# A change to a kernel

A Trainium2 kernel in raw Bass. Each change is traced through the code before it is run; then its result is given, and at the end why.

## The inputs

The reference program's inputs, by name, type and shape:

~~~text
L0_attn_emb: float32 [8, 512, 256]
L0_attn_W1: float32 [256, 256]
L0_attn_W2: float32 [256, 256]
L0_attn_W3: float32 [256, 256]
L0_attn_Wo: float32 [256, 256]
L0_ffn_gate_w: float32 [2, 256]
L0_ffn_w1: float32 [2, 256, 1024]
L0_ffn_b1: float32 [2, 1024]
L0_ffn_w2: float32 [2, 1024, 256]
L0_ffn_b2: float32 [2, 256]
L0_ffn_sw1: float32 [256, 1024]
L0_ffn_sb1: float32 [1024]
L0_ffn_sw2: float32 [1024, 256]
L0_ffn_sb2: float32 [256]
L1_attn_Wq: float32 [256, 1024]
L1_attn_Wk: float32 [256, 256]
L1_attn_Wv: float32 [256, 256]
L1_attn_Wo: float32 [1024, 256]
L1_ffn_w_gate: float32 [704, 256]
L1_ffn_w_up: float32 [704, 256]
L1_ffn_w_down: float32 [256, 704]
~~~

## The kernel

This version passes the check below. Parts that the changes do not touch are left out, as marked.

~~~python
import concourse.bass as bass
from concourse import mybir
from contextlib import ExitStack
F32 = mybir.dt.float32
F32R = mybir.dt.float32r
ALU = mybir.AluOpType
ACT = mybir.ActivationFunctionType
AX = mybir.AxisListType
UPTO = 6
P = 128
NBATCH, SEQ, D = 8, 512, 256
TT = SEQ // P
KD = D // P
HID = 1024
HJ = HID // P
NEXP = 3
STEPS = NEXP * HJ
LAG = 2
NH = LAG + 1
EPS = 1e-5
INTER, BLK = 704, 16
RW = 88
CH = INTER // 2
KI = [(0, 128), (128, 128), (256, 128), (384, 128), (512, 96), (608, 96)]
XB, HB, WB = TT * D // BLK, INTER // BLK, INTER // RW * D // BLK
STEP = 2.0 ** 22
H1, KV1, D1 = 16, 4, 64
QT1 = SEQ // P
S1 = H1 * QT1
TL1 = 9
WQKV = (H1 + 2 * KV1) * D1
FLAT1 = KV1 + H1 // 2
H0, D0 = 8, 32
# ... lines 34 to 40 stand in the diff
        n *= d
    flat = arena[:, start:start + n]
    if len(dims) == 1:
        return flat
    names = "abcd"[:len(dims)]
    return flat.rearrange(f"p ({' '.join(names)}) -> p {' '.join(names)}", **dict(zip(names, dims)))
class Layout:
    def __init__(self, arena, start, end):
        self.arena, self.at, self.end = arena, start, end
    def take(self, *dims):
        n = 1
        for d in dims:
            n *= d
        view = arena_view(self.arena, self.at, *dims)
        self.at += n
        assert self.at <= self.end, (self.at, self.end)
        return view
def macaron(nc, emb, l0, ffn0, l1, ffn1, tables, out):
    with ExitStack() as ctx:
        def sb(name, shape, dt):
            return ctx.enter_context(nc.sbuf_tensor(name, shape, dt))
        x = sb("x", [P, NBATCH * TT, D], F32)
        ident = sb("ident", [P, P], F32)
        half_neg = sb("half_neg", [P, TT], F32)
        ln_stats = sb("ln_stats", [P, TT, 6], F32)
# ... lines 66 to 72 left out
        R_ELEMS, F_ELEMS = 32128, 12416
        rounded = sb("rounded", [P, R_ELEMS], F32R)
        plain = sb("plain", [P, F_ELEMS], F32)
        psum = ctx.enter_context(nc.psum_tensor("psum", [P, 8, 512], F32))
        common = {n: ctx.enter_context(nc.semaphore(n)) for n in ("consts", "x_in", "out")}
        LN_SEMS = "ln_stat ln_mv ln_var ln_rstd xn"
        def ln_moments(dve, S, b):
            for t in range(TT):
                last = nc.vector.bn_stats(ln_stats[:, t, :], x[:, b * TT + t, :])
            last.then_inc(S["ln_stat"], 1)
            dve.wait_ge(S["ln_stat"], b + 1)
            nc.vector.tensor_copy(ln_mean[:, :], ln_stats[:, :, 1])
            for t in range(TT):
                last = nc.vector.bn_aggr(ln_mv[:, t, :], ln_stats[:, t, :])
            last.then_inc(S["ln_mv"], 1)
            dve.wait_ge(S["ln_mv"], b + 1)
            nc.vector.tensor_scalar(ln_var[:, :], ln_mv[:, :, 1], EPS, None, ALU.add).then_inc(S["ln_var"], 1)
        def ln_normalise(dve, S, b, xn, xn_free):
            dve.wait_ge(S["ln_rstd"], b + 1)
            xn_free(dve, b)
            for t in range(TT):
                last = nc.vector.tensor_scalar(xn[:, t, :], x[:, b * TT + t, :], ln_mv[:, t, 0:1],
                                               ln_rstd[:, t:t + 1], ALU.subtract, ALU.mult)
            last.then_inc(S["xn"], 1)
        def ln_vector(dve, S, b, xn, xn_free):
            ln_moments(dve, S, b)
            ln_normalise(dve, S, b, xn, xn_free)
# ... lines 100 to 102 left out
        def matmul3(out_, w_hi, w_lo, v_hi, v_lo, start, stop):
            nc.tensor.matmul(out_, w_hi, v_hi, start=start, stop=False)
            nc.tensor.matmul(out_, w_hi, v_lo, start=False, stop=False)
            return nc.tensor.matmul(out_, w_lo, v_hi, start=False, stop=stop)
        class Routed:
            R = Layout(rounded, 0, R_ELEMS)
            F = Layout(plain, 0, F_ELEMS)
# ... lines 110 to 112 left out
            xT_hi, xT_lo = R.take(KD, SEQ), R.take(KD, SEQ)
            h_hi, h_lo = R.take(NH, SEQ), R.take(NH, SEQ)
            raw = F.take(2, KD * HID)
            rows = F.take(P)
            xn = F.take(TT, D)
# ... lines 118 to 122 left out
            xT_ps = psum[:, 4:6, :]
            yT_ps = psum[:, 6:8, :].rearrange("p a (t d) -> p (a t) d", d=D)
            SEMS = ("rows raw0 raw1 w_hi w_lo cols gate_d gate_hi gate_lo " + LN_SEMS +
                    " xT_ps xT_hi xT_lo gate_ps mask h_ps h_masked h_hi h_lo l2 y_sb yT_ps x_new")
        NW = 2 * NEXP
        def routed_sync(sp, S):
# ... lines 129 to 136 left out
            for c in range(NW):
                e, second = c // 2, c % 2
                w = (w2 if second else w1)[e] if e < 2 else (sw2 if second else sw1)
                dst = Routed.raw[:, c % 2, :].rearrange("p (k n) -> p k n", n=D if second else HID)
# ... lines 141 to 143 left out
        def routed_weight(c):
            e = c // 2
            flat = (lambda v: v.rearrange("p a b -> p (a b)"))
# ... lines 147 to 149 left out
        def routed_scalar(act, S):
            R_ = Routed
            def xT_hi(b):
                act.wait_ge(S["xT_ps"], b + 1)
                act.wait_ge(S["h_ps"], STEPS * b)
                for k in range(KD):
                    nc.scalar.activation(R_.xT_hi[:, k, :], R_.xT_ps[:, k, :], ACT.Copy).then_inc(S["xT_hi"], 1)
# ... lines 157 to 160 left out
            def batch(b, final):
                for s in range(STEPS):
                    if s < 2 * HJ:
                        act.wait_ge(S["h_masked"], 2 * HJ * b + s + 1)
                        src = R_.h_masked[:, s % 2, :]
                    else:
                        act.wait_ge(S["h_ps"], STEPS * b + s + 1)
                        src = R_.h_ps[:, s % 2, :]
                    act.wait_ge(S["h_lo"], STEPS * b + max(s - 1, 0))
                    act.wait_ge(S["l2"], STEPS * b + max(s - NH + 1, 0))
                    nc.scalar.activation(R_.h_full[:, s % 2, :], src, ACT.Relu, bias=bias_t[:, s:s + 1])
                    nc.scalar.activation(R_.h_hi[:, s % NH, :], src, ACT.Relu,
                                         bias=bias_t[:, s:s + 1]).then_inc(S["h_hi"], 1)
                if not final:
                    xT_hi(b + 1)
                act.wait_ge(S["l2"], STEPS * (b + 1))
                act.wait_ge(S["yT_ps"], b)
                for k in range(KD):
                    nc.scalar.activation(R_.y_sb[:, k, :], R_.y_ps[:, k, :], ACT.Identity,
                                         bias=y_bias[:, k:k + 1], scale=0.5).then_inc(S["y_sb"], 1)
# ... lines 181 to 185 left out
            def batch(b):
                ln_gpsimd(pool, S, b)
# ... lines 188 to 190 left out
        def routed_vector(dve, S):
            R_ = Routed
# ... lines 193 to 211 left out
            def xn_free(eng, b):
                eng.wait_ge(S["xT_ps"], b)
            def xT_lo(b):
                for k in range(KD):
                    dve.wait_ge(S["xT_hi"], KD * b + k + 1)
                    nc.vector.tensor_tensor(R_.xT_lo[:, k, :], R_.xT_ps[:, k, :], R_.xT_hi[:, k, :].bitcast(F32),
                                            ALU.subtract).then_inc(S["xT_lo"], 1)
            ln_vector(dve, S, 0, R_.xn, xn_free)
            xT_lo(0)
            def batch(b, final):
# ... lines 222 to 241 left out
                for h in range(2):
                    xs = x[:, bass.ds(b * TT + 2 * h, 2), :]
                    nc.vector.tensor_tensor(xs, xs, R_.yT_ps[:, 2 * h:2 * h + 2, :],
                                            ALU.add).then_inc(S["x_new"], 1)
# ... lines 246 to 249 left out
        def routed_tensor(pe, S):
            R_ = Routed
            pe.wait_ge(S["rows"], 5 * 16)
            nc.tensor.transpose(psum[:, 0, 0:34], R_.rows[0:34, :], ident[0:34, 0:34]).then_inc(S["cols"], 1)
            def transpose_x(b):
                pe.wait_ge(S["xn"], b + 1)
                pe.wait_ge(S["mask"], b)
                for k in range(KD):
                    for t in range(TT):
                        last = nc.tensor.transpose(R_.xT_ps[:, k, t * P:(t + 1) * P],
                                                   R_.xn[:, t, k * P:(k + 1) * P], ident[:, :])
                last.then_inc(S["xT_ps"], 1)
            transpose_x(0)
            pe.wait_ge(S["gate_lo"], 1)
            pe.wait_ge(S["w_lo"], NW)
            def layer1(b, s):
# ... lines 266 to 272 left out
                for k in range(KD):
                    cols = slice(j * P, (j + 1) * P)
# ... lines 275 to 277 left out
            def layer2(b, s):
                e, j = s // HJ, s % HJ
                pe.wait_ge(S["h_lo"], STEPS * b + s + 1)
                for k in range(KD):
                    cols = slice(k * P, (k + 1) * P)
# ... lines 283 to 285 left out
            def batch(b, final):
                pe.wait_ge(S["xT_lo"], KD * (b + 1))
                for k in range(KD):
                    last = matmul3(R_.xT_ps[:, 0, :], R_.gate_hi[:, k, :], R_.gate_lo[:, k, :],
                                   R_.xT_hi[:, k, :], R_.xT_lo[:, k, :], k == 0, k == KD - 1)
                last.then_inc(S["gate_ps"], 1)
                for s in range(STEPS + LAG):
                    if s < STEPS:
                        layer1(b, s)
                    if s >= LAG:
                        layer2(b, s - LAG)
                    if s == 12 and not final:
                        transpose_x(b + 1)
                pe.wait_ge(S["y_sb"], KD * (b + 1))
                pe.wait_ge(S["x_new"], 2 * b)
                for t in range(TT):
                    for k in range(KD):
                        last = nc.tensor.transpose(R_.yT_ps[:, t, k * P:(k + 1) * P],
                                                   R_.y_sb[:, k, t * P:(t + 1) * P], ident[:, :])
                last.then_inc(S["yT_ps"], 1)
            batch(0, False)
            with pe.Fori(1, NBATCH - 1) as b:
                batch(b, False)
            batch(NBATCH - 1, True)
        class Attn0:
            R = Layout(rounded, 0, R_ELEMS)
            F = Layout(plain, 0, F_ELEMS)
            wqk_hi, wqk_lo = R.take(KD, 2 * D), R.take(KD, 2 * D)
            wv_hi, wv_lo = R.take(KD, D), R.take(KD, D)
# ... lines 315 to 320 stand in the diff
            pT_hi, pT_lo = R.take(QT0, SEQ), R.take(QT0, SEQ)
            on_hi, on_lo = R.take(QT0, D), R.take(QT0, D)
# ... lines 323 to 383 stand in the diff
                act.wait_ge(S["w_ps"], i + 1)
                nc.scalar.activation(dst, psum[:, i, :].rearrange("p (k n) -> p k n", k=KD),
                                     ACT.Copy).then_inc(S["w_hi"], 1)
            for j in range(QT0):
# ... lines 388 to 407 stand in the diff
                        h, i = divmod(e, QT0)
                        act.wait_ge(S["neg_max"], S0 * b + e + 1)
                        if i == 0:
                            act.wait_ge(S["pT_ps"], S0 * b + max(e - QT0, 0))
                        nc.scalar.activation(A.prob[:, h % 2, i, :], A.s_ps[:, e % 2, :], ACT.Exp,
                                             bias=A.neg_max[:, e:e + 1],
                                             accum_out=A.row_sum[:, i * H0 + h:i * H0 + h + 1]
                                             ).then_inc(S["prob"], 1)
                    if 0 <= t < S0:
                        act.wait_ge(S["pT_ps"], S0 * b + t + 1)
                        act.wait_ge(S["av"], S0 * b + max(t - QT0 + 1, 0))
                        nc.scalar.activation(A.pT_hi[:, t % QT0, :], A.pT_ps[:, t % 2, :],
                                             ACT.Copy).then_inc(S["pT_hi"], 1)
                    h, i = divmod(t - 2, QT0)
                    if i == QT0 - 1 and h >= 0:
                        act.wait_ge(S["av"], S0 * b + QT0 * (h + 1))
# ... lines 424 to 439 stand in the diff
            dve.wait_ge(S["zero"], 1)
            for e in range(2):
                for j in range(QT0):
                    for half in range(2):
                        for c2 in range(2):
                            src = A.raw[:, 3, e, :].rearrange("p (t c) -> p c t", c=8)[:, 2 * j + c2]
# ... lines 446 to 451 stand in the diff
                dve.wait_ge(S["w_hi"], i + 1)
                nc.vector.tensor_tensor(lo, psum[:, i, :].rearrange("p (k n) -> p k n", k=KD), hi.bitcast(F32),
                                        ALU.subtract).then_inc(S["w_lo"], 1)
            for j in range(QT0):
# ... lines 456 to 492 stand in the diff
                        dve.wait_ge(S["s_ps"], S0 * b + g + 1)
                        nc.vector.tensor_reduce(A.neg_max[:, g:g + 1], A.s_ps[:, g % 2, :], AX.X, ALU.max,
                                                negate=True).then_inc(S["neg_max"], 1)
                    if 0 <= t < S0:
                        dve.wait_ge(S["pT_hi"], S0 * b + t + 1)
# ... lines 498 to 532 stand in the diff
            for i in range(3):
                for k in range(KD):
                    for t in range(2):
                        last = nc.tensor.transpose(psum[:, i, k * D + t * P:k * D + (t + 1) * P],
                                                   A.raw[:, i, t, k * P:(k + 1) * P], ident[:, :])
                last.then_inc(S["w_ps"], 1)
            pe.wait_ge(S["sel"], 1)
            for j in range(QT0):
                for half in range(2):
                    for e in range(2):
                        last = nc.tensor.transpose(psum[:, 3 + j, half * D + e * P:half * D + (e + 1) * P],
# ... lines 544 to 578 stand in the diff
                        h, i = divmod(g, QT0)
                        pe.wait_ge(S["prob"], S0 * b + max(g - 1, 0))
                        nc.tensor.matmul(A.s_ps[:, g % 2, :], A.q[:, h, i * P:(i + 1) * P], A.k[:, h, :],
                                         start=True, stop=True).then_inc(S["s_ps"], 1)
                    if 0 <= t < S0:
                        h, i = divmod(t, QT0)
                        pe.wait_ge(S["prob"], S0 * b + QT0 * (h + 1))
                        pe.wait_ge(S["pT_lo"], S0 * b + max(t - 1, 0))
                        for j in range(QT0):
                            last = nc.tensor.transpose(A.pT_ps[:, t % 2, j * P:(j + 1) * P],
                                                       A.prob[:, h % 2, j, i * P:(i + 1) * P], ident[:, :])
                        last.then_inc(S["pT_ps"], 1)
                    if 0 <= a < S0:
                        h, i = divmod(a, QT0)
                        if i == 0:
                            pe.wait_ge(S["o_sb"], H0 * b + max(h - 1, 0))
                        pe.wait_ge(S["pT_lo"], S0 * b + a + 1)
                        for n, part in enumerate((A.pT_hi, A.pT_lo)):
# ... lines 597 to 622 stand in the diff
            wg_hi, wg_lo = R.take(KD, 2 * INTER), R.take(KD, 2 * INTER)
            wd_hi, wd_lo = R.take(len(KI), D), R.take(len(KI), D)
            xT_hi, xT_lo = R.take(TT, KD, P), R.take(TT, KD, P)
            hT_hi, hT_lo = R.take(2, len(KI) * P), R.take(2, len(KI) * P)
            xn = F.take(TT, D)
            x_abs = F.take(TT, D)
            xv = F.take(2, D)
            silu = F.take(2, INTER)
            h = F.take(2, INTER)
            h_abs = F.take(2, INTER)
            hv = F.take(2, INTER)
            x_amax, x_scale, x_inv = F.take(XB), F.take(XB), F.take(XB)
            x_back = F.take(XB)
            h_amax, h_scale, h_inv = F.take(HB), F.take(HB), F.take(HB)
            h_back = F.take(2, HB)
            W = Layout(plain, 0, F_ELEMS)
            raw_g, raw_u = W.take(INTER // RW, D), W.take(INTER // RW, D)
            raw_d = W.take(2, INTER)
            raw_abs = W.take(INTER // RW * D)
            w_amax, w_scale = W.take(WB), W.take(WB)
            w_inv, w_back = W.take(WB), W.take(WB)
            g_ps = psum[:, 0:4, 0:CH]
            hT_ps = psum[:, 4:6, :].rearrange("p a n -> p (a n)")
            y_ps = psum[:, 6, 0:D]
            xT_ps = psum[:, 7, 0:KD * P]
            SEMS = ("raw wq w_abs wv w_ps w_hi w_lo " + LN_SEMS + " xq x_abs xv xT_ps xT_hi xT_lo g_ps u_ps silu"
# ... lines 649 to 652 left out
        def quantise_scale(dve, sem, n, v, amax, scale, inv, back):
            nc.vector.tensor_reduce(amax, blocks(v), AX.X, ALU.max, apply_absolute_value=True).then_inc(sem, 1)
            dve.wait_ge(sem, n + 1)
            nc.vector.tensor_scalar(scale, amax, 1.0 / 6.0, 1e-12, ALU.mult, ALU.max).then_inc(sem, 1)
            dve.wait_ge(sem, n + 2)
            nc.vector.reciprocal(inv, scale).then_inc(sem, 1)
# ... lines 659 to 661 left out
            nc.vector.scalar_tensor_tensor(blocks(v), blocks(v), (1.0 - 2.0 ** -22) / STEP, wide, ALU.mult,
                                           ALU.mult).then_inc(sem, 1)
        def quantise_round(dve, sem, n, v, size):
            nc.vector.scalar_tensor_tensor(v, size, 1.5, v, ALU.max, ALU.add).then_inc(sem, 1)
            dve.wait_ge(sem, n + 5)
            nc.vector.scalar_tensor_tensor(v, size, 1.5, v, ALU.max, ALU.subtract).then_inc(sem, 1)
# ... lines 668 to 670 left out
        def fp4_weights():
            F_ = Fp4
            flat = (lambda v: v.rearrange("p a b -> p (a b)"))
            return [flat(F_.raw_g)[0:RW], flat(F_.raw_u)[0:RW], F_.raw_d[:, 0, :], F_.raw_d[:, 1, :]]
        def fp4_sync(sp, S):
            F_ = Fp4
            wg, wu, wd = ffn1
            sp.dma_start(F_.raw_g[0:RW], wg.rearrange("(t p) d -> p t d", p=RW)).then_inc(S["raw"], 16)
            sp.dma_start(F_.raw_u[0:RW], wu.rearrange("(t p) d -> p t d", p=RW)).then_inc(S["raw"], 16)
            sp.dma_start(F_.raw_d, wd.rearrange("(t p) n -> p t n", p=P)).then_inc(S["raw"], 16)
        def fp4_scalar(act, S):
            F_ = Fp4
# ... lines 683 to 686 left out
            for n in range(8):
                act.wait_ge(S["w_ps"], n + 1)
                nc.scalar.activation(fp4_wg(F_.wg_hi, n), psum[:, n, 0:CH], ACT.Copy).then_inc(S["w_hi"], 1)
            for n in range(3):
                act.wait_ge(S["w_ps"], 9 + n)
# ... lines 692 to 697 left out
            def xT_hi(g, slot):
                act.wait_ge(S["xT_ps"], g + 1)
                nc.scalar.activation(F_.xT_hi[:, slot], F_.xT_ps.rearrange("p (k n) -> p k n", k=KD),
                                     ACT.Copy).then_inc(S["xT_hi"], 1)
# ... lines 702 to 733 left out
        def fp4_wg(w, n):
            matrix, k, half = n // 4, n // 2 % 2, n % 2
            at = matrix * INTER + half * CH
            return w[:, k, at:at + CH]
        def fp4_gpsimd(pool, S):
            F_ = Fp4
# ... lines 740 to 757 left out
        def fp4_vector(dve, S):
            F_ = Fp4
# ... lines 760 to 781 left out
            def prepare_x(b):
                ln_vector(dve, S, b, F_.xn, lambda eng, b: None)
                dve.wait_ge(S["xn"], b + 1)
                xn = F_.xn.rearrange("p t d -> p (t d)")
# ... lines 786 to 788 left out
            def xT_lo(g, slot):
                dve.wait_ge(S["xT_hi"], g + 1)
                nc.vector.tensor_tensor(F_.xT_lo[:, slot], F_.xT_ps.rearrange("p (k n) -> p k n", k=KD),
                                        F_.xT_hi[:, slot].bitcast(F32), ALU.subtract).then_inc(S["xT_lo"], 1)
# ... lines 793 to 799 left out
            def add_y(g):
                dve.wait_ge(S["y_ps"], g + 1)
                xs = x[:, g, :]
                nc.vector.scalar_tensor_tensor(xs, F_.y_ps, 0.5, xs, ALU.mult, ALU.add).then_inc(S["x_new"], 1)
# ... lines 804 to 843 left out
        def fp4_tensor(pe, S):
            F_ = Fp4
            for n in range(8):
                matrix, k, half = n // 4, n // 2 % 2, n % 2
                pe.wait_ge(S["wv"], matrix + 1)
                raw = (F_.raw_g, F_.raw_u)[matrix]
# ... lines 850 to 854 left out
            for n in range(3):
                pe.wait_ge(S["w_lo"], n + 1)
                for i in range(2):
                    at, k = KI[2 * n + i]
# ... lines 859 to 863 left out
            def transpose_x(g, slot):
                pe.wait_ge(S["xv"], g + 1)
                pe.wait_ge(S["xT_lo"], g)
                for k in range(KD):
                    last = nc.tensor.transpose(F_.xT_ps[:, k * P:(k + 1) * P], F_.xv[:, slot % 2, k * P:(k + 1) * P],
                                               ident[:, :])
                last.then_inc(S["xT_ps"], 1)
            def gate_up(g, slot):
                pe.wait_ge(S["xT_lo"], g + 1)
                for c in range(4):
# ... lines 874 to 877 left out
                    cols = slice(c * CH, (c + 1) * CH)
# ... lines 879 to 890 left out
            def down(g, q):
                pe.wait_ge(S["hT_lo"], g + 1)
                pe.wait_ge(S["x_new"], g)
                for i, (at, k) in enumerate(KI):
                    cols = slice(i * P, (i + 1) * P)
# ... lines 896 to 920 left out
        class Attn1:
            R = Layout(rounded, 0, R_ELEMS)
            F = Layout(plain, 0, F_ELEMS)
            w_hi, w_lo = R.take(KD, WQKV), R.take(KD, WQKV)
            wo_hi, wo_lo = R.take(H1, D), R.take(H1, D)
# ... lines 926 to 930 left out
            pT_hi, pT_lo = pT[:, 0], pT[:, 1]
            xT = pT.rearrange("p a b c -> p (a b c)").rearrange("p (a b c) -> p a b c", a=2, b=KD)
            xT_hi, xT_lo = xT[:, 0], xT[:, 1]
            xn = F.take(TT, D)
            cos = F.take(TT, 2, D1 // 2)
            sin = F.take(TT, 2, D1)
            row_sum, r_sum, neg_max = F.take(3 * QT1), F.take(3 * QT1), F.take(3 * QT1)
            prob_at = F.at
            prob = F.take(3, QT1, SEQ)
            by_cos, by_sin = F.take(D + D1 * H1), F.take(D + D1 * H1)
            y_sb = by_cos[:, 0:KD * SEQ].rearrange("p (k n) -> p k n", k=KD)
            G = Layout(plain, prob_at, F_ELEMS)
            roped = G.take(TT, 2 * D + D1 * H1)
            G = Layout(plain, prob_at, F_ELEMS)
# ... lines 945 to 968 left out
            def batch(b, final):
                for h in range(H1):
                    if h == 2 and not final:
                        ln_gpsimd(pool, S, b + 1)
                    pool.wait_ge(S["r_sum"], H1 * b + h + 1)
                    for j in range(QT1):
                        pr = A.prob[:, h % 3, j, :]
                        at = QT1 * (h % 3) + j
                        nc.gpsimd.tensor_tensor(pr, pr, A.r_sum[:, at:at + 1].to_broadcast([P, SEQ]),
                                                ALU.mult).then_inc(S["norm"], 1)
# ... lines 979 to 1036 left out
            nc.vector.tensor_tensor(A.w_lo, A.raw, A.w_hi.bitcast(F32), ALU.subtract).then_inc(S["w_lo"], 1)
            dve.wait_ge(S["w_hi"], 2)
            nc.vector.tensor_tensor(A.wo_lo, A.raw_o, A.wo_hi.bitcast(F32), ALU.subtract).then_inc(S["w_lo"], 1)
# ... lines 1040 to 1120 left out
                    nc.vector.tensor_tensor(xs, xs, A.yT_ps[:, 2 * h:2 * h + 2, :], ALU.add).then_inc(S["x_new"], 1)
# ... lines 1122 to 1259 left out
    cos = np.repeat(np.cos(angle), 2, axis=-1).reshape(P, D)
    sin = np.stack((-np.sin(angle), np.sin(angle)), axis=-1).reshape(P, D)
    scale = H0 ** -0.5
    inv1 = (1.0 / np.float32(10000.0) ** (np.arange(0, D1, 2, dtype=np.float32) / np.float32(D1))).astype(np.float32)
    tokens = (np.arange(TT)[None, :] * P + np.arange(P)[:, None]).astype(np.float32)
# ... lines 1265 to 1267 left out
    both = (lambda a: np.stack((a * D1 ** -0.5, a), 2).astype(np.float32))
# ... lines 1269 to 1289 left out
~~~

## The check

Each version is built for the chip and then run in the instruction-level simulator with its race detector on. The run must end, and the outputs must be finite and agree with the reference within bounds. A version can fail by a data race, a semaphore race, a deadlock, NaN or inf, wrong values, a read of memory that it has not written, or a refusal by the build. The simulator fills memory that was never written with NaN and refuses most reads of bytes that still belong to an earlier tile. The race detector takes semaphore waits and drains, with what follows from them, as order. Queue order serves between TensorE's matmuls and transposes, except in the row-tile case below; on another engine it does not order a compute instruction's write after an earlier compute instruction's read, whatever the distance. It also counts as data races, when nothing orders them, two engines on one PSUM bank and 32-partition quadrant, reads included; two matmuls from different row tiles of one tiling mode into one bank and quadrant; and two Pool instructions in which different Q7 cores both read or both write the same 16 partitions, the cores being counted from each operand's start partition. A wait on an engine's compute instruction covers its earlier compute instructions. Most reads of SBUF or PSUM bytes last written under another tensor's name are refused, padding included.

## Change 1, to the kernel above

~~~diff
--- before.py
+++ after.py
@@ -34,7 +34,7 @@
 QT0 = SEQ // P
 S0 = H0 * QT0
 TL0 = 5
-STACK0 = 16 * 2 * 4 * 4 * 2
+NSTACK0 = 2 * 8
 def arena_view(arena, start, *dims):
     n = 1
     for d in dims:
@@ -315,6 +315,7 @@
             wo_hi, wo_lo = R.take(QT0, 2, D), R.take(QT0, 2, D)
             xT_hi, xT_lo = R.take(KD, SEQ), R.take(KD, SEQ)
             flat_hi, flat_lo = R.take(4, SEQ), R.take(4, SEQ)
+            pick = R.take(4, 4, P)
             q = R.take(H0, SEQ)
             k = R.take(H0, SEQ)
             v = R.take(H0, QT0, 2 * D0)
@@ -323,61 +324,55 @@
             prob = F.take(2, QT0, SEQ)
             xn = F.take(TT, D)
             roped = F.take(TT, 2 * D)
-            by_cos, by_sin = F.take(2, 2 * D), F.take(2, 2 * D)
+            by_cos, by_sin = F.take(2 * D), F.take(2 * D)
             cos, sin = F.take(2 * D), F.take(2 * D)
             o_sb = F.take(2, SEQ)
             o_all = F.take(QT0, D)
             row_sum, neg_max, r_sum = F.take(QT0 * H0), F.take(QT0 * H0), F.take(QT0 * H0)
             raw = prob[:, 0].rearrange("p a (t d) -> p a t d", d=D)
             wo_sel = prob[:, 1].rearrange("p a (b c) -> p (a b) c", c=P)
-            xT_ps = psum[:, 0:2, :]
-            qk_ps = psum[:, 2:4, :]
-            v_ps = psum[:, 4:8, 0:D]
+            oT_ps = psum[:, 0, 0:QT0 * P].rearrange("p (j n) -> p j n", n=P)
+            early_ps = psum[:, 1, :]
+            mix_ps = psum[:, 0:2, :]
             s_ps = psum[:, 2:4, :]
             pT_ps = psum[:, 4:6, :]
+            v_ps = psum[:, 4:6, :].rearrange("p a (b d) -> p (a b) d", d=D)
             o_ps = psum[0:2 * D0, 6:8, :]
-            oT_ps = psum[:, 0:2, 0:QT0 * P].rearrange("p b (j n) -> p b j n", n=P)
-            mix_ps = psum[:, 0:2, :]
-            SEMS = ("raw tables sel zero w_ps w_hi w_lo " + LN_SEMS + " xT_ps xT_hi xT_lo qk_ps rope_t roped v_ps v_hi"
-                    " v_lo flat_ps flat_hi flat_lo stack s_ps neg_max prob pT_ps pT_hi pT_lo av o_sb oT_ps o_red"
-                    " r_sum on on_hi on_lo mix_ps x_new")
+            flat_ps = (2, 3, 6, 7)
+            stack_ps = (4, 5, 2, 3)
+            SEMS = ("raw tables sel zero w_ps w_hi w_lo pick " + LN_SEMS + " xT_ps xT_hi xT_lo qk_ps qk_sb rope_t roped"
+                    " v_ps v_hi v_lo flat_ps flat_hi flat_lo stack_ps stack_act stack_dve s_ps neg_max prob pT_ps"
+                    " pT_hi pT_lo av o_sb oT_ps o_red r_sum on on_hi on_lo mix_ps x_new")
+            MOMENTS, NORMALISE, X_T, PROJECT = 1, 4, (7, 10), (13, 17, 21, 25)
         def attn0_sync(sp, S):
             A = Attn0
             for i, w in enumerate(l0):
                 sp.dma_start(A.raw[:, i], w.rearrange("(t p) d -> p t d", p=P)).then_inc(S["raw"], 16)
             sp.dma_start(A.cos, tables[0]).then_inc(S["tables"], 16)
             sp.dma_start(A.sin, tables[1]).then_inc(S["tables"], 16)
-            def batch(b):
-                sp.wait_ge(S["s_ps"], S0 * b)
-                for qk, stack, parts in ((0, A.q, (A.flat_hi, A.flat_hi, A.flat_lo, A.flat_lo)),
-                                         (1, A.k, (A.flat_hi, A.flat_lo, A.flat_hi, A.flat_lo))):
-                    sp.wait_ge(S["flat_lo"], 4 * b + 2 * qk + 2)
-                    for quarter, flat in enumerate(parts):
-                        for c in range(4):
-                            dst = stack[32 * quarter:32 * quarter + 32].rearrange(
-                                "p h (a c t) -> p c a h t", a=2, c=4)[:, c]
-                            src = flat[32 * c:32 * c + 32, 2 * qk:2 * qk + 2, :].rearrange(
-                                "p a (h t) -> p a h t", h=H0)
-                            for a in range(2):
-                                sp.dma_start(dst[:, a].bitcast(F32), src[:, a].bitcast(F32)).then_inc(S["stack"], 16)
-            batch(0)
-            with sp.Fori(1, NBATCH) as b:
-                batch(b)
         def attn0_gpsimd(pool, S):
             A = Attn0
             nc.gpsimd.memset(A.wo_sel, 0.0)
             nc.gpsimd.memset(A.o_sb, 0.0).then_inc(S["zero"], 1)
-            def batch(b):
+            pool.wait_ge(S["tables"], 2 * 16)
+            def early(b):
                 ln_gpsimd(pool, S, b)
+                sin = A.sin.rearrange("p (n a) -> p n a", a=2)
+                by_sin = A.by_sin.rearrange("p (n a) -> p n a", a=2)
                 for t in range(TT):
-                    pool.wait_ge(S["rope_t"], 2 * (TT * b + t + 1))
-                    if t == 0:
-                        pool.wait_ge(S["flat_ps"], 4 * b)
-                    nc.gpsimd.tensor_tensor(A.roped[:, t, :], A.by_cos[:, t % 2, :], A.by_sin[:, t % 2, :],
-                                            ALU.add).then_inc(S["roped"], 1)
-            batch(0)
+                    qk = A.roped[:, t, :]
+                    pair = qk.rearrange("p (n a) -> p n a", a=2)
+                    pool.wait_ge(S["qk_sb"], TT * b + t + 1)
+                    pool.wait_ge(S["roped"], TT * b + t)
+                    nc.gpsimd.tensor_tensor(A.by_cos, qk, A.cos, ALU.mult)
+                    nc.gpsimd.tensor_tensor(by_sin[:, :, 0], pair[:, :, 1], sin[:, :, 0], ALU.mult)
+                    nc.gpsimd.tensor_tensor(by_sin[:, :, 1], pair[:, :, 0], sin[:, :, 1],
+                                            ALU.mult).then_inc(S["rope_t"], 1)
+                    pool.wait_ge(S["rope_t"], TT * b + t + 1)
+                    nc.gpsimd.tensor_tensor(qk, A.by_cos, A.by_sin, ALU.add).then_inc(S["roped"], 1)
+            early(0)
             with pool.Fori(1, NBATCH) as b:
-                batch(b)
+                early(b)
         def attn0_scalar(act, S):
             A = Attn0
             for i, dst in enumerate((A.wqk_hi[:, :, 0:D], A.wqk_hi[:, :, D:2 * D], A.wv_hi)):
@@ -388,20 +383,36 @@
                 act.wait_ge(S["w_ps"], 4 + j)
                 nc.scalar.activation(A.wo_hi[:, j], psum[:, 3 + j, :].rearrange("p (a n) -> p a n", a=2),
                                      ACT.Copy).then_inc(S["w_hi"], 1)
-            def batch(b):
-                act.wait_ge(S["xT_ps"], b + 1)
-                for k in range(KD):
-                    nc.scalar.activation(A.xT_hi[:, k, :], A.xT_ps[:, k, :], ACT.Copy).then_inc(S["xT_hi"], 1)
+            def xT_hi(b, k):
+                act.wait_ge(S["xT_ps"], KD * b + k + 1)
+                act.wait_ge(S["v_ps"], TT * b)
+                nc.scalar.activation(A.xT_hi[:, k, :], A.early_ps, ACT.Copy).then_inc(S["xT_hi"], 1)
+            def qk_sb(b, t):
+                act.wait_ge(S["qk_ps"], TT * b + t + 1)
+                act.wait_ge(S["flat_ps"], 4 * b)
+                nc.scalar.activation(A.roped[:, t, :], A.early_ps, ACT.Copy).then_inc(S["qk_sb"], 1)
+            for k in range(KD):
+                xT_hi(0, k)
+            for t in range(TT):
+                qk_sb(0, t)
+            def batch(b, first, final):
                 act.wait_ge(S["av"], S0 * b)
                 for t in range(TT):
                     act.wait_ge(S["v_ps"], TT * b + t + 1)
                     for dst, src in v_moves(A.v, A.v_ps, t):
                         last = nc.scalar.activation(dst[:, :, 0:D0], src, ACT.Copy)
                     last.then_inc(S["v_hi"], 1)
-                act.wait_ge(S["stack"], STACK0 * b)
+                if not first:
+                    act.wait_ge(S["on"], b)
+                    nc.scalar.activation(A.on_hi[:, :, :], A.o_all[:, :, :], ACT.Copy).then_inc(S["on_hi"], 1)
                 for g in range(4):
                     act.wait_ge(S["flat_ps"], 4 * b + g + 1)
-                    nc.scalar.activation(A.flat_hi[:, g, :], psum[:, g, :], ACT.Copy).then_inc(S["flat_hi"], 1)
+                    nc.scalar.activation(A.flat_hi[:, g, :], psum[:, A.flat_ps[g], :],
+                                         ACT.Copy).then_inc(S["flat_hi"], 1)
+                for n in range(0, NSTACK0, 2):
+                    act.wait_ge(S["stack_ps"], NSTACK0 * b + n + 1)
+                    dst, src = stack_move(n)
+                    nc.scalar.activation(dst, src, ACT.Copy).then_inc(S["stack_act"], 1)
                 for g in range(S0 + TL0 + 3):
                     e, t = g - 1, g - TL0 - 1
                     if 0 <= e < S0:
@@ -424,16 +435,26 @@
                         act.wait_ge(S["oT_ps"], H0 * b + max(h - 1, 0))
                         nc.scalar.activation(A.o_sb[0:2 * D0, h % 2, :], A.o_ps[:, h % 2, :],
                                              ACT.Copy).then_inc(S["o_sb"], 1)
-                act.wait_ge(S["on"], b + 1)
-                nc.scalar.activation(A.on_hi[:, :, :], A.o_all[:, :, :], ACT.Copy).then_inc(S["on_hi"], 1)
-            batch(0)
-            with act.Fori(1, NBATCH) as b:
-                batch(b)
+                    if not final:
+                        if g - 1 in A.X_T:
+                            xT_hi(b + 1, A.X_T.index(g - 1))
+                        if g - 1 in A.PROJECT:
+                            qk_sb(b + 1, A.PROJECT.index(g - 1))
+            batch(0, True, False)
+            with act.Fori(1, NBATCH - 1) as b:
+                batch(b, False, False)
+            batch(NBATCH - 1, False, True)
+            act.wait_ge(S["on"], NBATCH)
+            nc.scalar.activation(A.on_hi[:, :, :], A.o_all[:, :, :], ACT.Copy).then_inc(S["on_hi"], 1)
         def v_moves(v, ps, t):
             for hp in range(2):
                 for c2 in range(2):
                     src = ps[64 * hp:64 * hp + 64, t, :].rearrange("p (a c d) -> p c a d", c=2, d=D0)[:, c2]
                     yield v[64 * c2:64 * c2 + 64, 2 * t + hp], src
+        def stack_move(n):
+            to = (Attn0.q, Attn0.k)[n // 8]
+            tokens = slice(n % 8 * (SEQ // 8), (n % 8 + 1) * (SEQ // 8))
+            return to[:, :, tokens], psum[:, Attn0.stack_ps[n % 4], :].rearrange("p (h t) -> p h t", h=H0)
         def attn0_vector(dve, S):
             A = Attn0
             dve.wait_ge(S["raw"], 4 * 16)
@@ -446,6 +467,13 @@
                             at = 64 * c2 + 32 * half
                             last = nc.vector.tensor_copy(A.wo_sel[:, (2 * j + half) * 2 + e, at:at + 32], src)
             last.then_inc(S["sel"], 1)
+            ln_moments(dve, S, 0)
+            for kind, quarters in enumerate(((0, 1), (2, 3), (0, 2), (1, 3))):
+                for at in range(4):
+                    last = nc.vector.tensor_scalar(A.pick[:, kind, :, D0 * at:D0 * (at + 1)],
+                                                   ident[:, :].rearrange("p (c d) -> p c d", d=D0),
+                                                   1.0 if at in quarters else 0.0, None, ALU.mult)
+            last.then_inc(S["pick"], 1)
             for i, (lo, hi) in enumerate(((A.wqk_lo[:, :, 0:D], A.wqk_hi[:, :, 0:D]),
                                           (A.wqk_lo[:, :, D:2 * D], A.wqk_hi[:, :, D:2 * D]),
                                           (A.wv_lo, A.wv_hi))):
@@ -456,37 +484,50 @@
                 dve.wait_ge(S["w_hi"], 4 + j)
                 nc.vector.tensor_tensor(A.wo_lo[:, j], psum[:, 3 + j, :].rearrange("p (a n) -> p a n", a=2),
                                         A.wo_hi[:, j].bitcast(F32), ALU.subtract).then_inc(S["w_lo"], 1)
-            dve.wait_ge(S["tables"], 2 * 16)
             def xn_free(eng, b):
-                eng.wait_ge(S["xT_ps"], b)
-            ln_vector(dve, S, 0, A.xn, xn_free)
-            def batch(b, final):
-                for k in range(KD):
-                    dve.wait_ge(S["xT_hi"], KD * b + k + 1)
-                    nc.vector.tensor_tensor(A.xT_lo[:, k, :], A.xT_ps[:, k, :], A.xT_hi[:, k, :].bitcast(F32),
-                                            ALU.subtract).then_inc(S["xT_lo"], 1)
-                cos, sin = A.cos, A.sin.rearrange("p (n a) -> p n a", a=2)
-                for t in range(TT):
-                    dve.wait_ge(S["qk_ps"], TT * b + t + 1)
-                    if t >= 2:
-                        dve.wait_ge(S["roped"], TT * b + t - 1)
-                    src = A.qk_ps[:, t % 2, :]
-                    pair = src.rearrange("p (n a) -> p n a", a=2)
-                    by_sin = A.by_sin[:, t % 2, :].rearrange("p (n a) -> p n a", a=2)
-                    nc.vector.tensor_tensor(A.by_cos[:, t % 2, :], src, cos, ALU.mult).then_inc(S["rope_t"], 1)
-                    nc.vector.tensor_tensor(by_sin[:, :, 0], pair[:, :, 1], sin[:, :, 0], ALU.mult)
-                    nc.vector.tensor_tensor(by_sin[:, :, 1], pair[:, :, 0], sin[:, :, 1],
-                                            ALU.mult).then_inc(S["rope_t"], 1)
+                eng.wait_ge(S["xT_ps"], KD * b)
+            def xT_lo(b, k):
+                dve.wait_ge(S["xT_hi"], KD * b + k + 1)
+                nc.vector.tensor_tensor(A.xT_lo[:, k, :], A.early_ps, A.xT_hi[:, k, :].bitcast(F32),
+                                        ALU.subtract).then_inc(S["xT_lo"], 1)
+            def normalise(b):
+                dve.wait_ge(S["prob"], S0 * (b + 1))
+                nc.vector.reciprocal(A.r_sum, A.row_sum).then_inc(S["r_sum"], 1)
+                dve.wait_ge(S["r_sum"], b + 1)
+                dve.wait_ge(S["o_red"], H0 * (b + 1))
+                o4 = A.o_all.rearrange("p j (h d) -> p (j h) d", h=H0)
+                nc.vector.tensor_tensor(o4, o4, A.r_sum.unsqueeze(2).to_broadcast([P, QT0 * H0, D0]),
+                                        ALU.mult).then_inc(S["on"], 1)
+            def on_lo(b):
+                dve.wait_ge(S["on_hi"], b + 1)
+                nc.vector.tensor_tensor(A.on_lo, A.o_all, A.on_hi.bitcast(F32), ALU.subtract).then_inc(S["on_lo"], 1)
+            def add_mix(b):
+                for e in range(2):
+                    dve.wait_ge(S["mix_ps"], 2 * b + e + 1)
+                    xs = x[:, bass.ds(b * TT + e, 2, 2), :]
+                    nc.vector.tensor_tensor(xs, xs, A.mix_ps[:, e, :].rearrange("p (a d) -> p a d", a=2),
+                                            ALU.add).then_inc(S["x_new"], 1)
+            ln_normalise(dve, S, 0, A.xn, xn_free)
+            for k in range(KD):
+                xT_lo(0, k)
+            def batch(b, first, final):
                 for t in range(TT):
                     dve.wait_ge(S["v_hi"], TT * b + t + 1)
                     for dst, src in v_moves(A.v, A.v_ps, t):
                         last = nc.vector.tensor_tensor(dst[:, :, D0:2 * D0], src, dst[:, :, 0:D0].bitcast(F32),
                                                        ALU.subtract)
                     last.then_inc(S["v_lo"], 1)
+                if not first:
+                    on_lo(b - 1)
                 for g in range(4):
                     dve.wait_ge(S["flat_hi"], 4 * b + g + 1)
-                    nc.vector.tensor_tensor(A.flat_lo[:, g, :], psum[:, g, :], A.flat_hi[:, g, :].bitcast(F32),
-                                            ALU.subtract).then_inc(S["flat_lo"], 1)
+                    nc.vector.tensor_tensor(A.flat_lo[:, g, :], psum[:, A.flat_ps[g], :],
+                                            A.flat_hi[:, g, :].bitcast(F32), ALU.subtract).then_inc(S["flat_lo"], 1)
+                for n in range(1, NSTACK0, 2):
+                    dve.wait_ge(S["stack_ps"], NSTACK0 * b + n + 1)
+                    nc.vector.tensor_copy(*stack_move(n)).then_inc(S["stack_dve"], 1)
+                if not first:
+                    add_mix(b - 1)
                 for g in range(S0 + TL0 + 6):
                     t = g - TL0 - 1
                     if g < S0:
@@ -498,35 +539,27 @@
                         nc.vector.tensor_tensor(A.pT_lo[:, t % QT0, :], A.pT_ps[:, t % 2, :],
                                                 A.pT_hi[:, t % QT0, :].bitcast(F32),
                                                 ALU.subtract).then_inc(S["pT_lo"], 1)
-                    if g == 10 and not final:
-                        ln_moments(dve, S, b + 1)
-                    if g == 13 and not final:
-                        ln_normalise(dve, S, b + 1, A.xn, xn_free)
+                    if not final:
+                        if g == A.MOMENTS:
+                            ln_moments(dve, S, b + 1)
+                        if g == A.NORMALISE:
+                            ln_normalise(dve, S, b + 1, A.xn, xn_free)
+                        if g - 1 in A.X_T:
+                            xT_lo(b + 1, A.X_T.index(g - 1))
                     h, i = divmod(t - 4, QT0)
                     if i == QT0 - 1 and h >= 0:
                         dve.wait_ge(S["oT_ps"], H0 * b + h + 1)
                         nc.vector.tensor_reduce(
                             A.o_all[:, :, h * D0:(h + 1) * D0],
-                            A.oT_ps[:, h % 2, :, 0:2 * D0].rearrange("p j (a d) -> p j d a", a=2),
+                            A.oT_ps[:, :, 0:2 * D0].rearrange("p j (a d) -> p j d a", a=2),
                             AX.X, ALU.add).then_inc(S["o_red"], 1)
-                dve.wait_ge(S["prob"], S0 * (b + 1))
-                nc.vector.reciprocal(A.r_sum, A.row_sum).then_inc(S["r_sum"], 1)
-                dve.wait_ge(S["r_sum"], b + 1)
-                dve.wait_ge(S["o_red"], H0 * (b + 1))
-                o4 = A.o_all.rearrange("p j (h d) -> p (j h) d", h=H0)
-                nc.vector.tensor_tensor(o4, o4, A.r_sum.unsqueeze(2).to_broadcast([P, QT0 * H0, D0]),
-                                        ALU.mult).then_inc(S["on"], 1)
-                dve.wait_ge(S["on_hi"], b + 1)
-                nc.vector.tensor_tensor(A.on_lo, A.o_all, A.on_hi.bitcast(F32), ALU.subtract).then_inc(S["on_lo"], 1)
-                for e in range(2):
-                    dve.wait_ge(S["mix_ps"], 2 * b + e + 1)
-                    xs = x[:, bass.ds(b * TT + e, 2, 2), :]
-                    nc.vector.tensor_tensor(xs, xs, A.mix_ps[:, e, :].rearrange("p (a d) -> p a d", a=2),
-                                            ALU.add).then_inc(S["x_new"], 1)
-            batch(0, False)
+                normalise(b)
+            batch(0, True, False)
             with dve.Fori(1, NBATCH - 1) as b:
-                batch(b, False)
-            batch(NBATCH - 1, True)
+                batch(b, False, False)
+            batch(NBATCH - 1, False, True)
+            on_lo(NBATCH - 1)
+            add_mix(NBATCH - 1)
         def attn0_tensor(pe, S):
             A = Attn0
             pe.wait_ge(S["raw"], 4 * 16)
@@ -544,35 +577,64 @@
                                                    A.wo_sel[:, (2 * j + half) * 2 + e, :], ident[:, :])
                 last.then_inc(S["w_ps"], 1)
             pe.wait_ge(S["w_lo"], 3 + QT0)
-            def batch(b):
-                pe.wait_ge(S["xn"], b + 1)
-                pe.wait_ge(S["x_new"], 2 * b)
+            def transpose_x(b, k):
+                if k == 0:
+                    pe.wait_ge(S["xn"], b + 1)
+                pe.wait_ge(S["xT_lo"], KD * b + k)
+                for t in range(TT):
+                    last = nc.tensor.transpose(A.early_ps[:, t * P:(t + 1) * P], A.xn[:, t, k * P:(k + 1) * P],
+                                               ident[:, :])
+                last.then_inc(S["xT_ps"], 1)
+            def project(ps, w_hi, w_lo, t):
+                cols = slice(t * P, (t + 1) * P)
                 for k in range(KD):
+                    last = matmul3(ps, A.xT_hi[:, k, cols], A.xT_lo[:, k, cols], w_hi[:, k, :], w_lo[:, k, :],
+                                   k == 0, k == KD - 1)
+                return last
+            def project_qk(b, t):
+                pe.wait_ge(S["xT_lo"], KD * (b + 1))
+                pe.wait_ge(S["qk_sb"], TT * b + t)
+                project(A.early_ps, A.wqk_hi, A.wqk_lo, t).then_inc(S["qk_ps"], 1)
+            def mix(b):
+                pe.wait_ge(S["on_lo"], b + 1)
+                for e in range(2):
+                    for half in range(2):
+                        for j in range(QT0):
+                            cols = slice(e * P, (e + 1) * P)
+                            last = matmul3(A.mix_ps[:, e, half * D:(half + 1) * D],
+                                           A.wo_hi[:, j, half, cols], A.wo_lo[:, j, half, cols],
+                                           A.on_hi[:, j, :], A.on_lo[:, j, :], j == 0, j == QT0 - 1)
+                    last.then_inc(S["mix_ps"], 1)
+            for k in range(KD):
+                transpose_x(0, k)
+            for t in range(TT):
+                project_qk(0, t)
+            pe.wait_ge(S["pick"], 1)
+            def batch(b, first, final):
+                for t in range(TT):
+                    project(A.v_ps[:, t, :], A.wv_hi, A.wv_lo, t).then_inc(S["v_ps"], 1)
+                for g in range(4):
+                    if g == 0:
+                        pe.wait_ge(S["roped"], TT * (b + 1))
                     for t in range(TT):
-                        last = nc.tensor.transpose(A.xT_ps[:, k, t * P:(t + 1) * P],
-                                                   A.xn[:, t, k * P:(k + 1) * P], ident[:, :])
-                last.then_inc(S["xT_ps"], 1)
-                pe.wait_ge(S["xT_lo"], KD * (b + 1))
-                def project(ps, w_hi, w_lo, t):
-                    cols = slice(t * P, (t + 1) * P)
-                    for k in range(KD):
-                        last = matmul3(ps, A.xT_hi[:, k, cols], A.xT_lo[:, k, cols], w_hi[:, k, :], w_lo[:, k, :],
-                                       k == 0, k == KD - 1)
-                    return last
-                for t in range(TT):
-                    if t >= 2:
-                        pe.wait_ge(S["rope_t"], 2 * (TT * b + t - 1))
-                    project(A.qk_ps[:, t % 2, :], A.wqk_hi, A.wqk_lo, t).then_inc(S["qk_ps"], 1)
-                    project(A.v_ps[:, t, :], A.wv_hi, A.wv_lo, t).then_inc(S["v_ps"], 1)
-                pe.wait_ge(S["roped"], TT * (b + 1))
-                for g in range(4):
-                    for t in range(TT):
-                        last = nc.tensor.transpose(psum[:, g, t * P:(t + 1) * P],
+                        last = nc.tensor.transpose(psum[:, A.flat_ps[g], t * P:(t + 1) * P],
                                                    A.roped[:, t, g * P:(g + 1) * P], ident[:, :])
                     last.then_inc(S["flat_ps"], 1)
-                pe.wait_ge(S["flat_lo"], 4 * (b + 1))
+                if not first:
+                    mix(b - 1)
                 pe.wait_ge(S["v_lo"], TT * (b + 1))
-                pe.wait_ge(S["stack"], STACK0 * (b + 1))
+                for n in range(NSTACK0):
+                    g, c = n // 4, n % 4
+                    if c == 0:
+                        pe.wait_ge(S["flat_lo"], 4 * b + max(g, 1) + 1)
+                    if n >= 4:
+                        pe.wait_ge(S["stack_dve" if n % 2 else "stack_act"], NSTACK0 // 2 * b + n // 2 - 1)
+                    for part, flat in enumerate((A.flat_hi, A.flat_lo)):
+                        last = nc.tensor.matmul(psum[:, A.stack_ps[n % 4], :], A.pick[:, g // 2 * 2 + part, c, :],
+                                                flat[:, g, :], start=part == 0, stop=part == 1)
+                    last.then_inc(S["stack_ps"], 1)
+                pe.wait_ge(S["stack_act"], NSTACK0 // 2 * (b + 1))
+                pe.wait_ge(S["stack_dve"], NSTACK0 // 2 * (b + 1))
                 for g in range(S0 + TL0 + 5):
                     t, a = g - TL0, g - TL0 - 2
                     if g < S0:
@@ -597,26 +659,30 @@
                             last = nc.tensor.matmul(A.o_ps[:, h % 2, :], A.v[:, h, i, :], part[:, a % QT0, :],
                                                     start=i == 0 and n == 0, stop=i == QT0 - 1 and n == 1)
                         last.then_inc(S["av"], 1)
+                    if not final:
+                        if g in A.X_T:
+                            pe.wait_ge(S["x_new"], 2 * b)
+                            transpose_x(b + 1, A.X_T.index(g))
+                        if g in A.PROJECT:
+                            project_qk(b + 1, A.PROJECT.index(g))
                     h, i = divmod(a - 2, QT0)
                     if i == QT0 - 1 and h >= 0:
+                        if h == 0:
+                            pe.wait_ge(S["x_new"], 2 * b)
+                        pe.wait_ge(S["o_red"], H0 * b + h)
                         pe.wait_ge(S["o_sb"], H0 * b + h + 1)
-                        pe.wait_ge(S["o_red"], H0 * b + max(h - 1, 0))
                         for j in range(QT0):
-                            last = nc.tensor.transpose(A.oT_ps[:, h % 2, j, :], A.o_sb[:, h % 2, j * P:(j + 1) * P],
+                            last = nc.tensor.transpose(A.oT_ps[:, j, :], A.o_sb[:, h % 2, j * P:(j + 1) * P],
                                                        ident[:, :])
                         last.then_inc(S["oT_ps"], 1)
-                pe.wait_ge(S["on_lo"], b + 1)
-                for e in range(2):
-                    for half in range(2):
-                        for j in range(QT0):
-                            cols = slice(e * P, (e + 1) * P)
-                            last = matmul3(A.mix_ps[:, e, half * D:(half + 1) * D],
-                                           A.wo_hi[:, j, half, cols], A.wo_lo[:, j, half, cols],
-                                           A.on_hi[:, j, :], A.on_lo[:, j, :], j == 0, j == QT0 - 1)
-                    last.then_inc(S["mix_ps"], 1)
-            batch(0)
-            with pe.Fori(1, NBATCH) as b:
-                batch(b)
+                if not final:
+                    pe.wait_ge(S["qk_sb"], TT * (b + 2))
+                pe.wait_ge(S["o_red"], H0 * (b + 1))
+            batch(0, True, False)
+            with pe.Fori(1, NBATCH - 1) as b:
+                batch(b, False, False)
+            batch(NBATCH - 1, False, True)
+            mix(NBATCH - 1)
         class Fp4:
             R = Layout(rounded, 0, R_ELEMS)
             F = Layout(plain, 0, F_ELEMS)
~~~

### Trace

1. Hunks in order.
- `STACK0` becomes `NSTACK0 = 16`.
- Attn0 layout: `pick` added to `rounded`; `by_cos`, `by_sin` single; PSUM views remapped (`early_ps` bank 1, `oT_ps` bank 0, `v_ps` banks 4 and 5, `flat_ps` banks 2, 3, 6, 7, `stack_ps` banks 4, 5, 2, 3); new semaphores.
- Sync: the stacking DMAs go, with their waits on `s_ps` and `flat_lo`.
- GpSimd: takes the whole rope, in place in `roped`.
- Scalar: `xT_hi` and `qk_sb` from `early_ps`, even stack moves, `on_hi` deferred a batch.
- Vector: writes `pick`, odd stack moves, `xT_lo` moved inside the loop, `on_lo` and `add_mix` deferred.
- Tensor: x transposes and qk projection moved into the loop, `v` projection at the batch start, stacking by matmul, `mix(b - 1)` deferred.

2. Space. `rounded`: wqk 2048, wv 1024, wo 4096, xT 2048, flat 4096, pick 2048, q 4096, k 4096, v 2048, pT 4096, on 2048 make 31744 elements, against 32128. `plain`: prob 4096, xn 1024, roped 2048, by 1024, cos and sin 1024, o_sb 1024, o_all 1024, three of 32 make 11360, against 12416. Both fit.

3. `pick` contents. `pick[:, kind, c, 32*at + d]` receives `ident[:, 32c + d]` times 1 or 0. As the stationary operand it copies flat row 32c+d to output row 32at+d for the chosen quarters. For q, kinds 0 and 1 give hi, hi, lo, lo; for k, kinds 2 and 3 give hi, lo, hi, lo. That equals the removed DMA layout. PE waits `pick` before the first batch.

4. Rope on Pool. Could `by_cos` be rewritten while the add still reads it? For t=1, b=0, `pool.wait_ge(S["roped"], TT * b + t)` asks 1, which is the finished add of t=0. Could the add overwrite `qk` before the products read it? `rope_t >= t + 1` covers all three products. Operands are in SBUF and start on the same partition. Closed. `roped` is refilled by ACT only after `flat_ps >= 4 * b`, the transposes of the previous batch.

5. `early_ps`, bank 1. Transposing k=1 waits `xT_lo >= 1`, after ACT and DVE both read k=0. `project_qk(0, 0)` waits `xT_lo >= 2`; t=1 waits `qk_sb >= 1`. In the loop, `transpose_x(b + 1, 0)` at g=7 waits `x_new >= 2 * b`, after `add_mix(b - 1)` read banks 0 and 1. `mix(b - 1)` runs after `roped >= TT * (b + 1)`, so every `qk_sb` read of bank 1 is over. At startup `w_lo >= 7` precedes all of this and follows the ACT reads through `w_hi`. These orders hold.

6. `v_ps`. The new view is `psum[:, 4:6, :].rearrange("p a (b d) -> p (a b) d", d=D)`, with D=256, so b=2. Slots t=0 and t=1 are columns 0..255 and 256..511 of bank 4; t=2 and t=3 fill bank 5. The old view `psum[:, 4:8, 0:D]` gave each t its own bank. Does anything keep PE off bank 4 while slot 0 is read?

7. PE, batch 0: `for t in range(TT): project(A.v_ps[:, t, :], A.wv_hi, A.wv_lo, t).then_inc(S["v_ps"], 1)`. No wait stands inside the loop. After t=0, `v_ps` is 1 and PE goes on with six matmuls into bank 4, all 128 partitions.

8. ACT, batch 0: `act.wait_ge(S["av"], 0)` passes, then `act.wait_ge(S["v_ps"], 1)` passes on the t=0 increment, and `v_moves` makes ACT read slot 0 on partitions 0..63 and 64..127. Nothing delays ACT until `v_ps` is 2, and nothing delays PE until `v_hi` is 1. PE's writes of t=1 and ACT's reads of t=0 are unordered on bank 4, in all four quadrants. The columns are disjoint, but the Trainium skill's PSUM page says that two engines on the same bank and quadrant collide whether or not the bytes are the same. The check counts this as a data race.

9. A second pair: DVE waits `v_hi >= 1` and reads slot 0 of bank 4, while ACT, after `v_ps >= 2`, reads slot 1 of bank 4. ACT has no wait on `v_lo`, so these reads are unordered as well, and the check includes reads. Bank 5 repeats both pairs for t=2 and t=3, and each later batch repeats them all. The two accumulation groups are not at fault: t=0 ends before t=1 starts, so clearing the bits loses no sum.

10. Remaining places: stack banks. n=0 waits `v_lo >= 4` (banks 4, 5) and `flat_lo >= 2` (banks 2, 3 free). n=4 waits `stack_act >= 1`, n=5 `stack_dve >= 1`; n=15 waits `stack_dve >= 6`, which is n=11. The loop then waits 8 of each. `flat_ps` into bank 6 follows `o_sb`, and the per-bank flat reads go ACT then DVE.

11. Deferred tail. `mix(b - 1)` needs `on_lo >= b`; DVE needs `on_hi >= b`; ACT needs `on >= b` and its own `v_hi` moves, which PE fed before `mix`. No cycle appears. `oT_ps` in single bank 0 waits `o_red >= 8b + h`, so its earlier reader is done; h=0 waits `x_new` for the earlier mix. ACT rewrites `row_sum` only after `on >= b`, past the reciprocal. After the last batch, `on_lo(7)`, `mix(7)`, `add_mix(7)` run with matching counts.

12. Weighing. The layout, values, semaphore counts and liveness hold up as traced. The one fault is the packing of two `v_ps` slots per bank with per-slot signalling. It lacks an order on every schedule, and it is met at the first batch of Attn0, between PE's t=1 projection and ACT's t=0 copy. The forecast is a data race on PSUM bank 4.

Verdict before the run: it fails with a data race (chance of passing: 4 in 100).

### Result

The version failed with a data race.

~~~text
PsumBankConflict: PSUM bank conflict (core 0): Activation READ(psum) and the earlier PE WRITE(psum) both use PSUM bank 4, partitions 0-31, and nothing orders them: the earlier instruction is PE instruction #2553 and engine Activation is only synchronized with PE instructions through #2547.
Prior Instruction I-4313 :  PE Matmult out=[dt.float32@psum_set+2304:[[4096, 128], [1, 256]]] in=[dt.float32r@rounded_set+2304:[[32128, 128], [1, 256]], dt.float32r@rounded_set+8832:[[32128, 128], [1, 128]]] start_tensor_calc=False stop_tensor_calc=True tile_size=(128, 128) tile_position=(0, 0)  update:S[attn_b_v_ps]++1
Current Instruction I-2423 : ACT Activation wait:S[attn_b_v_ps]>=1 out=[dt.float32r@rounded_set+23552:[[32128, 64], [64, 4], [1, 32]]] in=[dt.float32@psum_set+2048:[[4096, 64], [64, 4], [1, 32]], 0, 1, 0] func=ActivationFunctionType.Copy 
~~~

## Trying a fix

Steps 6 to 8 found this fault: PE #2553, writing psum+2304 (bank 4, slot t=1), races I-2423 reading psum+2048 after `v_ps>=1`, which covers PE only through #2547. One bank per slot also closes step 9's reader pair; banks 6 and 7 then need `v_lo` before the flats.

~~~diff
--- before.py
+++ after.py
@@ -337,5 +337,5 @@
             s_ps = psum[:, 2:4, :]
             pT_ps = psum[:, 4:6, :]
-            v_ps = psum[:, 4:6, :].rearrange("p a (b d) -> p (a b) d", d=D)
+            v_ps = psum[:, 4:8, 0:D]
             o_ps = psum[0:2 * D0, 6:8, :]
             flat_ps = (2, 3, 6, 7)
@@ -617,4 +617,6 @@
                     if g == 0:
                         pe.wait_ge(S["roped"], TT * (b + 1))
+                    if g >= 2:
+                        pe.wait_ge(S["v_lo"], TT * b + g + 1)
                     for t in range(TT):
                         last = nc.tensor.transpose(psum[:, A.flat_ps[g], t * P:(t + 1) * P],
~~~

Each slot's PE write, ACT read and DVE read now own a bank. Flat g=2 reuses bank 6 after `v_lo >= 4b + 3`, and g=3 reuses bank 7 after `4b + 4`. No `v_hi` or `v_lo` step needs a flat of the same batch, so no cycle appears. The previous batch's last `o_sb` wait frees banks 6 and 7. The main risk is a second fault hidden in the reordered batches or in left-out lines. Chance of passing: 86 in 100.

The patched version passed the check.

The pass confirms the bank rule as the cause and bears out the new order; the patched version was not run on a chip. The patch cures the fault. The two waits are exact: flats g=2 and g=3 follow the last read of slots 2 and 3. Given up are the packing of `v` into two banks and the overlap of those two flats with the copies of the same slots. Neither hunk was tested alone.

## Why change 1 failed

The deciding rule goes by bank and 32-partition quadrant, not by column; it comes from the check and from the Trainium skill's PSUM page. Before the change `psum[:, 4:8, 0:D]` gave each t its own bank, so one increment per t was enough.

A chip could raise the collision error and return wrong data when the two accesses overlap in time: that page measures errors and wrong data when TensorE writes meet ScalarE reads on one bank and quadrant, disjoint columns included.

The trace in hindsight. Steps 6 to 8 decided it, and they hold. The space sum of step 2 agrees with the message as well: `v` begins at 23552. The second pair of step 9, DVE on slot 0 against ACT on slot 1, follows from the code but is not named in the message; the patched version lacks it, since each t has its own bank there. The failing run did not reach the stack counts and the deferred tail of steps 10 and 11; the patched version, which leaves those lines alone, ran them and passed.

To carry over. When a change packs several PSUM tiles into one bank, check that any two accesses by different engines to that bank and a common 32-partition quadrant are ordered, in either direction: the later one must wait for the earlier, also when they touch different tiles. Disjoint columns give no protection.
